# A change to a kernel

A Trainium2 kernel in raw Bass. Each change is traced through the code before it is run; then its result is given, and at the end why.

## The inputs

From the reference program:

~~~python
kernel_name = 'mk_adaln_attn_ffn_d1_seqx_r8_5a3939'
~~~

The reference program's inputs, by name, type and shape:

~~~text
x: float32 [32, 32, 512]
itok_B_0_30: int32 [32]
itok_B_0_7: int32 [32]
L0_cond_weights: float32 [32, 32, 32]
L0_attn_wq: float32 [512, 512]
L0_attn_wk: float32 [512, 512]
L0_attn_wv: float32 [512, 512]
L0_attn_wo: float32 [512, 512]
L0_cond2_W: float32 [512, 512]
L0_cond2_Wr: float32 [8, 512]
L0_cond2_A: float32 [8, 16, 512]
L0_cond2_B: float32 [8, 512, 16]
L0_ffn_up: float32 [16, 32, 128]
L0_ffn_down: float32 [16, 128, 32]
L0_ffn_perm: int32 [512]
~~~

## The kernel

This version passes the check below. Parts that the changes do not touch are left out, as marked.

~~~python
from contextlib import ExitStack
import numpy as np
import concourse.bass as bass
from concourse import mybir
F32 = mybir.dt.float32
F32R = mybir.dt.float32r
I32 = mybir.dt.int32
U32 = mybir.dt.uint32
BF16 = mybir.dt.bfloat16
ALU = mybir.AluOpType
ACT = mybir.ActivationFunctionType
AX_X = mybir.AxisListType.X
P = 128
B, T, D = 32, 32, 512
NH, HD = 32, 16
E, R = 8, 16
FH, FD, FM = 16, 32, 128
LANG_BIAS, SCALING = 5.0, 2.0
KC = D // P
# ... lines 20 to 22 left out
G = TILES // GT
N = GT * P
# ... lines 25 to 31 left out
for _name, _n in [("select", SC * T), ("pair", 2), ("pos", 1), ("expert", E), ("ident", P), ("cos", T), ("sin", T),
                  ("causal", T), ("head", HG), ("half", 2), ("pick", E), ("tie", E * E)]:
# ... lines 34 to 37 left out
def constants(weights):
    p = np.arange(P)
    c = np.zeros((P, CW), np.float32)
# ... lines 41 to 52 left out
    put("half", (p // (2 * T))[:, None] == np.arange(2)[None])
# ... lines 54 to 59 left out
def build(nc, x, xT, who, wq, wk, wv, wo, w2b, wr, wa, up, down, consts, cols, out):
    ctx = ExitStack()
    with ctx:
        def sb(name, shape, dt=F32):
            return ctx.enter_context(nc.sbuf_tensor(name, shape, dt))
        def sem(name):
            return ctx.enter_context(nc.semaphore(name))
# ... lines 67 to 86 left out
        xt = sb("xt", [P, 2, KC, N])
# ... lines 88 to 104 left out
        raw_w2b = [xt[:, r, :, :].rearrange("p c n -> p (c n)")[:, 0:WB] for r in range(2)] + [
# ... lines 106 to 129 left out
        hs = act_flat[:, 2 * N:3 * N]
# ... lines 131 to 148 left out
        zeros = rot[:, 0, 0:P]
# ... lines 150 to 153 left out
        BANKS = {"A": 2, "S": 2, "F": 4}
        rings = {r: [ctx.enter_context(nc.psum_tensor(f"ps_{r}{i}", [P, 512], F32)) for i in range(n)]
                 for r, n in BANKS.items()}
        full = {r: [sem(f"{r}{i}_full") for i in range(n)] for r, n in BANKS.items()}
        free = {r: [sem(f"{r}{i}_free") for i in range(n)] for r, n in BANKS.items()}
        def A(g, k):
            if g == 0:
                return "A", k if k < Q else k - V + 2
            return "A", 8 * g - 6 + k
        def S_at(g):
            return 8 * g if g else 2
        def cond_banks(g):
            if g == 1:
                return [("S", 2 + r) for r in range(2)]
            return [A(g, COND + r) for r in range(2)] + ([("S", r) for r in range(2)] if g == 0 else [])
        def QK(g, i):
            if g == 0:
                return Fi(("Q", "K")[i // 2], i % 2)
            return A(g, (Q, K_)[i // 2] + i % 2)
        def S_scores(g, i):
            if g == G - 1:
                return A(G, i) if i < 2 else ("S", S_at(g) + i - 2)
            if g == 0 and i < 2:
                return Fi("scores", i)
            return "S", S_at(g) + i
        def PVi(g, t):
            if g == G - 1:
                return A(G, 2 + t)
            return "S", S_at(g) + 4 + (2 if g else 1) * t
        def S_down(g, h):
            if g + 1 < G - 1:
                return "S", S_at(g + 1) + 5 + 2 * h
            return "S", S_at(G - 1) + 2 * (g - (G - 2)) + 2 + h
        F_AT = {}
        def f_fill(*names):
            for name in names:
                F_AT[name] = len(F_AT)
        f_fill(("sel",), ("Q", 0), ("Q", 1), ("K", 0), ("K", 1), ("scores", 0),
               ("scores", 1))
        f_fill(("w2", 0), ("w2", 1), ("w2", 2), ("b", 0), ("w2", 3))
        def f_ffn(g):
            f_fill((g, "LR"), (g, "LH"), (g, "W", 0), (g, "LT"))
            if g + 1 < G:
                f_fill((g, "W", 1))
            f_fill((g, "GTR"))
            f_fill(*((g, "UP", r, j) for r in range(2) for j in range(4)))
        for _g in range(G):
            if _g:
                f_ffn(_g - 1)
# ... lines 203 to 209 stand in the diff
            return A(G, 6) if (g, i) == (G - 1, 1) else Fi(g, "W", i)
# ... lines 211 to 217 stand in the diff
            return wsel[:, :, :, :].rearrange("p d r t -> p t r d")[:, GT * g:GT * g + GT, :, :]
        def vz_of(g, t):
            return vz[:, (GT * g + t) % 3, :, :, :]
        def half_at(s, r):
            return r if s == 0 else 1 - r
        def prep(name, k=0):
            return Fi(name, k)
        def wait_rope(eng, g, i):
            if (g, i) == (0, 3):
                eng.wait_ge(roped_v, 1)
            else:
                eng.wait_ge(roped, ropes_to(g, i))
        def wait_kbd(eng, g, t, c):
            s, n = kbd_at[g, t, c]
            eng.wait_ge(s, n)
        COND, Q, K_, V = 0, 2, 4, 6
        def bank(item):
            r, n = item
            return rings[r][n % BANKS[r]]
        def half_of(part, r, cs=slice(0, KC)):
            return xc[:, part, cs, :, P // 2 * r:P // 2 * r + P // 2]
        def by_half(item, chunks=KC):
            return bank(item)[:, 0:chunks * P].rearrange("p (c t n) -> p c t n", c=chunks, t=GT)
        def first_cond(h, r):
            return cond_banks(0)[2 * h + r]
        def wait_free(eng, item):
            r, n = item
            if n >= BANKS[r]:
                eng.wait_ge(free[r][n % BANKS[r]], n // BANKS[r])
        def wait_full(eng, item):
            r, n = item
            eng.wait_ge(full[r][n % BANKS[r]], n // BANKS[r] + 1)
        def wait_read(eng, item):
            r, n = item
            eng.wait_ge(free[r][n % BANKS[r]], n // BANKS[r] + 1)
# ... lines 253 to 258 left out
        def wait_scored(eng, n):
            tile, c = n // KC, n % KC
            if c == KC - 1:
                wait_full(eng, S_scores(tile // GT, 2 * (tile % GT) + 1))
            else:
                eng.wait_ge(scored, (KC - 1) * tile + c + 1)
        def wait_pv(eng, n):
            tile, c = n // 4, n % 4
            if c == 3:
                wait_full(eng, PVi(tile // GT, tile % GT))
            else:
                eng.wait_ge(pv_done, 3 * tile + c + 1)
        def s_full(item):
            return full[item[0]][item[1] % BANKS[item[0]]]
        def s_free(item):
            return free[item[0]][item[1] % BANKS[item[0]]]
        d_x = [sem(f"d_x{g}") for g in range(G)]
        d_cst, d_con, d_ids = sem("d_cst"), sem("d_con"), sem("d_ids")
        zero_ready = sem("zero_ready")
        d_w = {n: sem(f"d_{n}") for n in ("wq", "wk", "wv", "wo", "w2b", "a", "r")}
        d_wq1, d_wq2 = sem("d_wq1"), sem("d_wq2")
        d_xt = [sem(f"d_xt{g}") for g in range(G)]
        d_x1 = [sem(f"d_x1_{g}") for g in range(G)]
        d_up, d_dn = sem("d_up"), sem("d_dn")
        w_hi, w_lo, wo_lo = sem("w_hi"), sem("w_lo"), sem("wo_lo")
        d_out = [sem(f"d_out{g}") for g in range(G)]
        onehot_ready = sem("onehot_ready")
        setup = sem("setup")
        wbd_ready = sem("wbd_ready")
        prep_hi = sem("prep_hi")
        rows_ready = sem("rows_ready")
        d_cols, unperm_ready = sem("d_cols"), sem("unperm_ready")
        y_hi, y_low = sem("y_hi"), sem("y_low")
        xc_hi = sem("xc_hi")
        rot_shuf, rot_sin, roped = sem("rot_shuf"), sem("rot_sin"), sem("roped")
        rot_v, roped_v = sem("rot_v"), sem("roped_v")
        kbd_v, kbd_p, kbd_a, scored = sem("kbd_v"), sem("kbd_p"), sem("kbd_a"), sem("scored")
        maxed, exped = sem("maxed"), sem("exped")
        mask_ready = sem("mask_ready")
        summed, recip, normed, turned = sem("summed"), sem("recip"), sem("normed"), sem("turned")
        pbd_a, pbd_v, pv_done = sem("pbd_a"), sem("pbd_v"), sem("pv_done")
        xc_again = sem("xc_again")
        o_hi = sem("o_hi")
        x1_hi, x1_low = sem("x1_hi"), sem("x1_low")
        gstep, gex_ready = sem("gstep"), sem("gex_ready")
        gap, gexp = sem("gap"), sem("gexp")
        hg_hi, hg_ready = sem("hg_hi"), sem("hg_ready")
        kbd_by = {"a": kbd_a, "p": kbd_p, "v": kbd_v}
        kbd_at, made = {}, {"a": 0, "p": 0, "v": 0}
        def blocks_by(g, engine, *tiles_chunks):
            for t, c in tiles_chunks:
                made[engine] += 1
                kbd_at[g, t, c] = kbd_by[engine], made[engine]
        blocks_by(0, "a", (0, 0), (0, 1), (1, 2))
        blocks_by(0, "v", (0, 2), (0, 3))
        blocks_by(0, "p", (1, 0), (1, 1), (1, 3))
        blocks_by(1, "a", (0, 0), (1, 0))
        blocks_by(1, "v", (0, 2), (1, 2))
        blocks_by(1, "p", (0, 1), (0, 3), (1, 1), (1, 3))
        for _g in range(2, G):
            blocks_by(_g, "v", (0, 0), (0, 2), (1, 0), (1, 2))
            blocks_by(_g, "p", (0, 1), (0, 3), (1, 1), (1, 3))
        x_d = x.rearrange("(g t b) c d -> g (b c) t d", g=G, t=GT)
        out_d = out.rearrange("(g c p) n -> g p c n", g=G, p=P)
        w_d = {"wq": wq, "wk": wk, "wv": wv, "wo": wo}
        block = ctx.enter_context(nc.Block())
        @block.sync
        def _(sp):
            def load_x(g):
                sp.dma_start(xs[:, g % XS, :, :], x_d[g]).then_inc(d_x[g], 16)
            def load_xt(g):
                sp.dma_start(xt[:, g % 2, :, :], xT[g]).then_inc(d_xt[g], 16)
            def load_w(name):
                sp.dma_start(raw[name], w_d[name].rearrange("(c p) k -> p c k", p=P)).then_inc(d_w[name], 16)
            sp.dma_start(cst[:, 0:EARLY], consts[:, 0:EARLY]).then_inc(d_cst, 16)
            load_x(0)
            wq_rows = wq.rearrange("(c p) k -> p c k", p=P)
            sp.dma_start(raw["wq"][:, 0:1, :], wq_rows[:, 0:1, :]).then_inc(d_w["wq"], 16)
            sp.dma_start(raw["wq"][:, 1:2, :], wq_rows[:, 1:2, :]).then_inc(d_wq1, 16)
            sp.dma_start(raw["wq"][:, 2:4, :], wq_rows[:, 2:4, :]).then_inc(d_wq2, 16)
            sp.dma_start(cst[:, EARLY:CW], consts[:, EARLY:CW]).then_inc(d_con, 16)
            load_w("wk")
            load_w("wv")
            load_x(1)
            wait_w(sp, "wk")
            load_w("wo")
            sp.dma_start(raw_a, wa.rearrange("(c p) k -> p c k", p=P)).then_inc(d_w["a"], 16)
            sp.dma_start(upw[:, :, :], up).then_inc(d_up, 16)
            sp.dma_start(dn[:, :, :], down).then_inc(d_dn, 16)
            sp.dma_start(rT[:, :, :], wr.rearrange("(c p) k -> p c k", p=P)).then_inc(d_w["r"], 16)
            for it in cond_banks(0):
                wait_full(sp, it)
            load_x(2)
            for it in cond_banks(1):
                wait_full(sp, it)
            load_x(3)
            wait_full(sp, prep("w2", KC - 1))
            load_xt(0)
            load_xt(1)
            for r in range(2):
                wait_full(sp, A(2, COND + r))
            sp.dma_start(col_no, cols).then_inc(d_cols, 16)
            for g in range(G - 1):
                for i in range(2):
                    wait_read(sp, WOi(g, i))
                sp.dma_start(out_d[g], xt[:, g % 2, :, :]).then_inc(d_x1[g], 16)
                if g + 2 < G:
                    sp.wait_ge(d_x1[g], 16)
# ... lines 367 to 378 stand in the diff
                for c in range(KC):
                    pool.indirect_dma_start(out=raw_w2b[c], out_offset=None, in_=w2b,
                                            in_offset=bass.IndirectOffsetOnAxis(
                                                ap=permc[:, c:c + 1].bitcast(U32), axis=0)
                                            ).then_inc(d_w["w2b"], 16)
            def rope(g, i):
                dst = (qr, kr)[i // 2][:, 2 * (i % 2):2 * (i % 2) + 2, :].rearrange("p c (b d) -> p (c b) d", d=T)
                rv = rot_of(g, i).rearrange("p c (b d) -> p (c b) d", d=T)
                pool.wait_ge(rot_shuf, ropes_to(g, i))
                pool.tensor_tensor(rv, rv, con("sin").unsqueeze(1).to_broadcast([P, 2 * N // T, T]),
                                   ALU.mult).then_inc(rot_sin, 1)
                pool.wait_ge(rot_sin, ropes_to(g, i))
                wait_read(pool, QK(g, i))
                pool.tensor_tensor(dst, dst, rv, ALU.add).then_inc(roped, 1)
            def k_blocks(g, t, c):
                n = 8 * g + 4 * t + c
                wait_rope(pool, g, 2 + c // 2)
                if g:
                    wait_scored(pool, n - GT * KC)
                kv = kr[:, c, P * t:P * t + P].rearrange("p (b s) -> p b s", b=BT)
                pool.tensor_tensor(
                    kbd[:, t, c, :, :].rearrange("p b (h s) -> p b h s", h=HG),
                    kv.unsqueeze(2).to_broadcast([P, BT, HG, T]),
                    con("head").unsqueeze(1).unsqueeze(3).to_broadcast([P, BT, HG, T]),
                    ALU.mult).then_inc(kbd_p, 1)
            def again(g):
                if g:
                    wait_read(pool, cond_banks(g)[0])
                else:
                    for h in range(2):
                        wait_read(pool, first_cond(h, 0))
                for part in range(2):
                    pool.tensor_copy(half_of(part, 2), half_of(part, 0)).then_inc(xc_again, 1)
            def wo_half(h):
                rows = slice(2 * h, 2 * h + 2)
# ... lines 414 to 416 left out
            def add_rows(g, *cs):
                if cs[0] == 0:
                    pool.wait_ge(rows_ready, G - 1)
                    pool.wait_ge(d_x1[g], 16)
                for c in cs:
                    wait_read(pool, S_down(g, c // 2))
                    pool.indirect_dma_start(out=out, out_offset=bass.IndirectOffsetOnAxis(
                                                ap=row_at[:, g, c:c + 1], axis=0),
                                            in_=y[:, c, :], in_offset=None, compute_op=ALU.add
                                            ).then_inc(d_out[g], 16)
# ... lines 427 to 472 left out
        def _(pe):
            def mm3(dst, hi_l, lo_l, hi_r, lo_r, start, stop, skip=False):
                pe.matmul(dst, hi_l, hi_r, start=start, stop=False, skip_group_check=skip)
                pe.matmul(dst, hi_l, lo_r, start=False, stop=False, skip_group_check=skip)
                return pe.matmul(dst, lo_l, hi_r, start=False, stop=stop, skip_group_check=skip)
            def prep_w2(k):
# ... lines 479 to 482 left out
                last.then_inc(s_full(it), 1)
            def prep_b():
# ... lines 485 to 488 left out
                last.then_inc(s_full(it), 1)
            def select():
                it = Fi("sel")
                for j in range(BT):
                    at = slice(T * j, T * j + T)
                    last = pe.matmul(bank(it)[at, 0:SC * T], onehot[:, at], wst[:, :],
                                     start=True, stop=True, skip_group_check=True)
                last.then_inc(s_full(it), 1)
            def first_conds():
                pe.wait_ge(d_x[0], 16)
                pe.wait_ge(wbd_ready, 1)
                for c in range(KC):
                    for t in range(GT):
                        for r in range(2):
                            it = first_cond(c // 2, r)
                            rows = slice(P // 2 * r, P // 2 * r + P // 2)
                            at = P * (c % 2) + P // 2 * t
                            last = pe.matmul(bank(it)[:, at:at + P // 2], xs[rows, 0, t, P * c:P * c + P],
                                             wbd[rows, t, :, :], start=True, stop=True, skip_group_check=True)
                            if t == GT - 1 and c % 2:
                                last.then_inc(s_full(it), 1)
            def cond(g, t):
# ... lines 511 to 516 left out
                for c in range(KC):
                    for r, it in enumerate(its):
                        rows = slice(P // 2 * r, P // 2 * r + P // 2)
                        at = P * c + P // 2 * t
                        last = pe.matmul(bank(it)[:, at:at + P // 2], xs[rows, g % XS, t, P * c:P * c + P],
                                         wbd[rows, t, :, :], start=True, stop=True, skip_group_check=True)
                        if t == GT - 1 and c == KC - 1:
                            last.then_inc(s_full(it), 1)
            def first_q():
# ... lines 526 to 529 left out
                for k in range(KC):
# ... lines 531 to 534 left out
                    for i, it in enumerate(its):
# ... lines 536 to 541 left out
                        if k == KC - 1:
                            last.then_inc(s_full(it), 1)
            def qk(g, name, i):
# ... lines 545 to 559 left out
                last.then_inc(s_full(it), 1)
            def v(g, t):
                it = A(g, V + t)
# ... lines 563 to 566 left out
                for k in range(KC):
                    if g == 0 and t == 0 and k % 2 == 0:
                        wait_w(pe, "wv", k // 2 + 1)
                    for r in range(2):
                        at, half = slice(P // 2 * r, P // 2 * r + P), slice(D // 2 * r, D // 2 * r + D // 2)
                        last = mm3(bank(it)[:, half], xc[:, 0, k, t, at], xc[:, 1, k, t, at],
                                   W[:, 0, k, half], W[:, 1, k, half], r == 0 and k == 0, r == 1 and k == KC - 1,
                                   skip=True)
                last.then_inc(s_full(it), 1)
            def scores(g, t):
# ... lines 577 to 581 left out
                for r, it in enumerate(its):
                    rows = slice(P // 2 * r, P // 2 * r + T)
                    pe.matmul(bank(it)[:, :], ident_b[rows, :, :],
                              mask_b[rows, :].unsqueeze(1).to_broadcast([T, NH // 2, T]),
                              start=True, stop=False, skip_group_check=True)
                wait_rope(pe, g, 3)
                for c in range(KC):
                    wait_kbd(pe, g, t, c)
                    for b in range(BT):
                        at = P * t + T * b
                        s, q = divmod(b, 2)
                        for r in range(2):
                            rows = slice(P // 2 * r, P // 2 * r + P // 2)
                            strip = T * (2 * half_at(s, r) + q)
                            last = pe.matmul(bank(its[s])[strip:strip + T, P * c:P * c + P],
                                             qr[rows, c, at:at + T], kbd[rows, t, c, b, :], start=False, stop=True,
                                             skip_group_check=True)
                        if c == KC - 1 and q:
                            last.then_inc(s_full(its[s]), 1)
                    if c < KC - 1:
                        last.then_inc(scored, 1)
            def pv(g, t, c):
                it = PVi(g, t)
                if c == 0:
                    wait_free(pe, it)
                    wait_read(pe, A(g, V + t))
# ... lines 608 to 613 left out
                for k in (2 * (c % 2), 2 * (c % 2) + 1):
                    at = P * k + P // 2 * s
                    for j in range(4):
                        last = pe.matmul(bank(it)[32 * j:32 * j + 32, at:at + P // 2],
                                         vz_of(g, t)[:, 4 * k + j, 2 * s:2 * s + 2, :],
                                         pbd_of(g, t, s)[:, 4 * k + j, :], start=True, stop=True,
                                         skip_group_check=True)
                last.then_inc(pv_done if c < KC - 1 else s_full(it), 1)
            def wo_proj(g, i):
# ... lines 623 to 633 left out
                last.then_inc(s_full(it), 1)
            def router(g):
                it = Fi(g, "LR")
# ... lines 637 to 639 left out
                for k in range(KC):
                    last = pe.matmul(bank(it)[T * k:T * k + T, 0:N], rT[:, k, :], xt[:, g % 2, k, :],
                                     start=True, stop=True, skip_group_check=True)
                last.then_inc(s_full(it), 1)
            def lora_down(g, i):
                it = Fi(g, "LH")
# ... lines 646 to 651 left out
                if i == 1:
                    last.then_inc(s_full(it), 1)
            def turn_logits(g):
                it = Fi(g, "LT")
                wait_free(pe, it)
                wait_read(pe, Fi(g, "LR"))
# ... lines 658 to 660 left out
                last.then_inc(s_full(it), 1)
            def turn_gates(g):
                it = Fi(g, "GTR")
# ... lines 664 to 668 left out
                last.then_inc(s_full(it), 1)
# ... lines 670 to 677 left out
            def experts_lora(g, i):
                it = Wi(g, i)
                pe.wait_ge(hg_ready, g + 1)
                for h in range(2):
                    c = 2 * i + h
                    last = mm3(bank(it)[:, N * h:N * h + N], bT[:, 0, P * c:P * c + P], bT[:, 1, P * c:P * c + P],
                               hg[:, 0, :], hg[:, 1, :], False, h == 1, skip=True)
                last.then_inc(s_full(it), 1)
            def ffn_up(g, r):
                wait_read(pe, Wi(g, r))
                for c in (2 * r, 2 * r + 1):
                    for j in range(4):
                        it = Fi(g, "UP", r, j)
                        if c % 2 == 0:
                            wait_free(pe, it)
                        at = slice(FD * j, FD * j + FD)
                        last = pe.matmul(bank(it)[:, N * (c % 2):N * (c % 2) + N], upw[at, c, :], x2[at, c, :],
                                         start=True, stop=True)
                        if c % 2:
                            last.then_inc(s_full(it), 1)
            def ffn_down(g, c):
                alone = g == G - 1 and c // 2 == 1
                it = Y_chunk(c) if alone else S_down(g, c // 2)
                at = 0 if alone else N * (c % 2)
                if at == 0:
                    wait_free(pe, it)
                for j in range(4):
                    if c % 2 == 0:
                        wait_read(pe, Fi(g, "UP", c // 2, j))
                for j in range(4):
                    last = pe.matmul(bank(it)[32 * j:32 * j + 32, at:at + N],
                                     dn[:, 4 * c + j, :], act[:, c // 2, j, c % 2, :],
                                     start=True, stop=True)
                if c % 2 or alone:
                    last.then_inc(s_full(it), 1)
            def unpermute(c, part, i, first=False, last=False):
# ... lines 714 to 736 stand in the diff
            v(0, 0)
            v(0, 1)
            cond(1, 0)
            cond(1, 1)
            pe.wait_ge(d_con, 16)
            pe.wait_ge(d_w["w2b"], 16 * KC)
            prep_w2(0)
            prep_w2(1)
            scores(0, 0)
            scores(0, 1)
            for g in range(G):
                more = g + 1 < G
                if g:
                    router(g - 1)
                    lora_down(g - 1, 0)
                    lora_down(g - 1, 1)
                    if more:
                        experts_base(g - 1, 0)
                        turn_logits(g - 1)
                    else:
                        turn_logits(g - 1)
                        experts_base(g - 1, 0)
                    experts_base(g - 1, 1)
                    experts_base(g - 1, 2)
                    if not more:
                        turn_gates(g - 1)
                    experts_base(g - 1, 3)
                if more:
                    qk(g + 1, "wq", 0)
# ... lines 766 to 821 left out
                    scores(g + 1, 0)
                wo_proj(g, 0)
                wo_proj(g, 1)
                if more:
                    scores(g + 1, 1)
                if g == 0:
                    wait_read(pe, prep("w2", KC - 1))
                    wait_read(pe, prep("b"))
                    wait_w(pe, "a", 1)
                    pe.wait_ge(d_w["r"], 16)
                    pe.wait_ge(d_up, 16)
                    pe.wait_ge(d_dn, 16)
            ffn_down(G - 2, 2)
            ffn_down(G - 2, 3)
            router(G - 1)
            lora_down(G - 1, 0)
            turn_logits(G - 1)
            lora_down(G - 1, 1)
            experts_base(G - 1, 0)
            experts_base(G - 1, 1, (0, 1))
            turn_gates(G - 1)
            experts_base(G - 1, 1, (2, 3))
            experts_base(G - 1, 2, (0,))
            experts_lora(G - 1, 0)
            experts_base(G - 1, 2, (1, 2, 3))
            ffn_up(G - 1, 0)
            experts_base(G - 1, 3)
            experts_lora(G - 1, 1)
            ffn_down(G - 1, 0)
            ffn_down(G - 1, 1)
# ... lines 852 to 867 stand in the diff
                unpermute(3, 0, i)
                pe.wait_ge(y_low, 1)
                unpermute(2, 1, i)
                pe.wait_ge(y_low, 2)
                unpermute(3, 1, i, last=True)
        @block.scalar
        def _(sc):
            def copy(dst, src):
                return sc.activation(dst, src, ACT.Copy)
            def w_his(name, src, dst, landed, halves=(0, 1)):
                for h, got in enumerate(landed):
                    if h not in halves:
                        continue
                    if got is not None:
                        sc.wait_ge(got, 16)
                    rows = slice(KC // len(landed) * h, KC // len(landed) * h + KC // len(landed))
                    copy(dst[:, 0, rows, :], src[:, rows, :]).then_inc(w_hi, 1)
            def blocks(g):
                wait_read(sc, Fi("sel"))
                for it in cond_banks(g - 1):
                    wait_full(sc, it)
                for b in range(2):
                    i = sc.activation(wbd[:, :, b, :].rearrange("p t (r d) -> p t r d", r=BT), wsel_of(g), ACT.Copy,
                                      scale=con("pair")[:, b:b + 1])
                i.then_inc(wbd_ready, 1)
            def masks():
                sc.wait_ge(d_con, 16)
                copy(mask_b[:, :], con("causal")).then_inc(mask_ready, 1)
                for r in range(2):
                    rows = slice(P // 2 * r, P // 2 * r + T)
                    copy(ident_b[rows, :, :], con("ident")[rows, rows].unsqueeze(1).to_broadcast([T, BT, T])
                         ).then_inc(mask_ready, 1)
            def turned_hi(it, dst):
                wait_full(sc, it)
                copy(dst, bank(it)[:, :]).then_inc(prep_hi, 1)
            def cond_hi(g, r):
                it = cond_banks(g)[r]
                wait_full(sc, it)
# ... lines 906 to 915 left out
            def first_cond_hi(h, r):
                it = first_cond(h, r)
                wait_full(sc, it)
                sc.activation(half_of(0, r, slice(2 * h, 2 * h + 2)), by_half(it, 2), ACT.Copy).then_inc(xc_hi, 1)
            def v_out(g, t):
                it = A(g, V + t)
# ... lines 922 to 925 left out
                sc.activation(vz_of(g, t)[:, :, 0:4:3, :], heads, ACT.Copy, scale=con("half")[:, 0:1])
                for r in range(2):
                    last = sc.activation(vz_of(g, t)[:, :, 2 - r, :], heads[:, :, r, :], ACT.Copy,
                                         scale=con("half")[:, 1:2])
# ... lines 930 to 941 left out
            def h_out(g):
                it = Fi(g, "LH")
                wait_full(sc, it)
                copy(hs, bank(it)[:, 0:N]).then_inc(s_free(it), 1)
# ... lines 946 to 959 left out
            def gelu(g, r):
                for j in range(4):
                    it = Fi(g, "UP", r, j)
# ... lines 963 to 972 left out
            def y_out(g, i):
                it = S_down(g, i)
                wait_full(sc, it)
                if g:
                    sc.wait_ge(d_out[g - 1], 16 * KC)
                copy(y[:, 2 * i:2 * i + 2, :], bank(it)[:, :].rearrange("p (c n) -> p c n", n=N)
                     ).then_inc(s_free(it), 1)
            def y_his(i):
                wait_full(sc, WOi(G - 1, 1))
                split_hi(S_down(G - 1, i), y2[:, 0, 2 * i:2 * i + 2, :], y_hi)
            def y_hi_chunk(c):
                it = Y_chunk(c)
                wait_full(sc, it)
                copy(y2[:, 0, c, :], bank(it)[:, 0:N]).then_inc(y_hi, 1)
            def o_out(g, t):
                if g + 1 < G:
                    wait_full(sc, A(g + 1, V + t))
                split_hi(PVi(g, t), attn[:, 0, :, t, :], o_hi)
            def x1_out(g, i):
                wait_read(sc, WOi(g, i))
                copy(x1[:, 0, 2 * i:2 * i + 2, :], xt[:, g % 2, 2 * i:2 * i + 2, :]).then_inc(x1_hi, 1)
# ... lines 994 to 1062 left out
                    probs_block(g, 0, 1)
                    exp(g, 2)
                    exp(g, 3)
                    gelu_table(g - 1)
                    o_out(g, 0)
                    x2_out(g - 1, 0)
                    x2_out(g - 1, 1)
                    probs_block(g, 1, 0)
                    gelu(g - 1, 0)
                    o_out(g, 1)
                    gelu(g - 1, 1)
                    y_out(g - 1, 0)
                    exp_table()
                if more:
                    exp(g + 1, 0)
                    exp(g + 1, 1)
                x1_out(g, 0)
                if g + 2 < G:
                    wait_full(sc, WOi(g, 1))
                    cond_hi(g + 2, 0)
                x1_out(g, 1)
                if g + 2 < G:
                    cond_hi(g + 2, 1)
            y_out(G - 2, 1)
            gate_exp(G - 1)
            h_out(G - 1)
            gelu_table(G - 1)
            x2_out(G - 1, 0)
            gelu(G - 1, 0)
            y_his(0)
# ... lines 1093 to 1098 stand in the diff
            def step(ins):
                steps[0] += 1
                ins.then_inc(setup, 1)
                ve.wait_ge(setup, steps[0])
            def split_lo(it, hi, lo, s_hi, n_hi):
                ve.wait_ge(s_hi, n_hi)
                src = bank(it)[:, 0:hi.free_size()]
                if len(hi.shape) == 3:
                    src = src.rearrange("p (c n) -> p c n", n=hi.shape[-1])
                wait_full(ve, it)
                ve.tensor_tensor(lo, src, hi.bitcast(F32), ALU.subtract).then_inc(s_free(it), 1)
            def w_los(name, src, dst, n, halves=(0, 1)):
                for h in halves[:n]:
                    rows = slice(KC // n * h, KC // n * h + KC // n)
                    ve.wait_ge(w_hi, W_AT[name] + h + 1)
                    ve.tensor_tensor(dst[:, 1, rows, :], src[:, rows, :], dst[:, 0, rows, :].bitcast(F32),
                                     ALU.subtract).then_inc(w_lo, 1)
            def w2_los(*ks):
                for k in ks:
                    split_lo(prep("w2", k), WT["w2"][:, 0, k, :], WT["w2"][:, 1, k, :], prep_hi,
                             k + 1 if k < KC - 1 else KC + 1)
            def cond_lo(g, r):
                it = cond_banks(g)[r]
                ve.wait_ge(xc_hi, GT * g + r + 3)
                wait_full(ve, it)
                ve.tensor_tensor(half_of(1, r), by_half(it), half_of(0, r).bitcast(F32), ALU.subtract
                                 ).then_inc(s_free(it), 1)
            def first_cond_lo(h, r):
                it = first_cond(h, r)
                cs = slice(2 * h, 2 * h + 2)
                ve.wait_ge(xc_hi, 2 * h + r + 1)
                wait_full(ve, it)
                ve.tensor_tensor(half_of(1, r, cs), by_half(it, 2), half_of(0, r, cs).bitcast(F32), ALU.subtract
                                 ).then_inc(s_free(it), 1)
            def turn_selected():
                it = Fi("sel")
# ... lines 1135 to 1137 left out
            def blocks(g):
                wait_read(ve, Fi("sel"))
# ... lines 1140 to 1145 left out
            def rope(g, i):
# ... lines 1147 to 1155 left out
                half = HD // 2
                order = [(j + half) if j % HD < half else (j - half) for j in range(32)]
# ... lines 1158 to 1162 left out
                if (g, i) == (0, 3):
# ... lines 1164 to 1169 left out
                    ve.tensor_tensor(dst, dst, rv, ALU.add).then_inc(roped_v, 1)
# ... lines 1171 to 1190 left out
            def sums(g, i):
                n = 4 * g + i
                ve.wait_ge(exped, n + 1)
                ve.tensor_reduce(sm[:, i, :], pr[:, i, :, :], AX_X, ALU.add).then_inc(summed, 1)
# ... lines 1195 to 1210 left out
            def add_x(g, i):
                it = WOi(g, i)
                half = xt[:, g % 2, 2 * i:2 * i + 2, :]
                wait_full(ve, it)
                ve.wait_ge(d_xt[g], 16)
                ve.tensor_tensor(half, bank(it)[:, :].rearrange("p (c n) -> p c n", n=N), half, ALU.add
                                 ).then_inc(s_free(it), 1)
            def x1_lo(g, i):
                at = slice(2 * i, 2 * i + 2)
                ve.wait_ge(x1_hi, 2 * g + i + 1)
                ve.tensor_tensor(x1[:, 1, at, :], xt[:, g % 2, at, :], x1[:, 0, at, :].bitcast(F32), ALU.subtract
                                 ).then_inc(x1_low, 1)
            def unpermuter():
                wait_full(ve, A(G - 1, Q + 1))
                ve.wait_ge(d_cols, 16)
                for c in range(KC):
                    ve.tensor_scalar(unperm[:, c, :], col_no, permf[:, c:c + 1], None, ALU.is_equal
                                     ).then_inc(unperm_ready, 1)
            def y_lo_half():
                split_lo(S_down(G - 1, 0), y2[:, 0, 0:2, :], y2[:, 1, 0:2, :], y_hi, 1)
            def y_lo_chunk(c):
                it = Y_chunk(c)
                ve.wait_ge(y_hi, c)
                wait_full(ve, it)
                ve.tensor_tensor(y2[:, 1, c, :], bank(it)[:, 0:N],
                                 y2[:, 0, c, :].bitcast(F32), ALU.subtract).then_inc(y_low, 1)
            def x2_second():
                it = Wi(G - 1, 1)
                wait_full(ve, it)
                ve.tensor_copy(x2[:, 2:4, :], bank(it)[:, :].rearrange("p (c n) -> p c n", n=N)
# ... lines 1241 to 1249 stand in the diff
                wait_full(ve, it)
                ve.tensor_copy(lg, bank(it)[:, 0:N]).then_inc(s_free(it), 1)
            gsteps = [0]
            def gate(ins):
                gsteps[0] += 1
                ins.then_inc(gstep, 1)
                ve.wait_ge(gstep, gsteps[0])
            def gates_top(g):
                it = Fi(g, "LT")
                wide = [P, GT, E]
                def w(v):
                    return v.unsqueeze(2).to_broadcast(wide)
                wait_full(ve, it)
                ve.tensor_tensor(L, bank(it)[:, 0:GT * E].rearrange("p (t e) -> p t e", t=GT),
                                 bias[:, GT * g:GT * g + GT, :], ALU.add).then_inc(s_free(it), 1)
                wait_read(ve, it)
                gate(ve.tensor_reduce(m1, L, AX_X, ALU.max))
                ve.tensor_tensor(odds, L, w(m1), ALU.subtract).then_inc(gap, 1)
                pairs = [P, GT, E, E]
                gate(ve.tensor_tensor(over, L.unsqueeze(2).to_broadcast(pairs), L.unsqueeze(3).to_broadcast(pairs),
                                      ALU.subtract))
                tie = con("tie").rearrange("p (e f) -> p e f", e=E).unsqueeze(1).to_broadcast(pairs)
                gate(ve.tensor_tensor(over, over, tie, ALU.is_ge))
                gate(ve.tensor_reduce(rank, over, AX_X, ALU.add))
            def gates_out(g):
                ve.wait_ge(gexp, g + 1)
                gate(ve.scalar_tensor_tensor(out=top, in0=rank, scalar=1.5, in1=odds, op0=ALU.is_lt, op1=ALU.mult))
                gate(ve.tensor_reduce(total, top, AX_X, ALU.add))
                gate(ve.reciprocal(inverse, total))
                for t in range(GT):
                    last = ve.tensor_scalar(gex[:, t, :, :], top[:, t, :].unsqueeze(2).to_broadcast([P, E, R]),
                                            inverse[:, t:t + 1], SCALING, ALU.mult, ALU.mult)
                last.then_inc(gex_ready, 1)
            def gate_h(g):
                it = Fi(g, "GTR")
                wait_full(ve, it)
                wait_read(ve, Fi(g, "LH"))
                ve.tensor_tensor(hgf, bank(it)[:, 0:N], hs, ALU.mult).then_inc(s_free(it), 1)
# ... lines 1288 to 1304 left out
            def rows_at():
                step(ve.tensor_copy(permf, permc[:, :]))
                for g in range(G - 1):
                    ve.tensor_scalar(row_at[:, g, :], permc[:, :], 1.0, float(D * g), ALU.mult, ALU.add
                                     ).then_inc(rows_ready, 1)
            ve.memset(zeros, 0.0).then_inc(zero_ready, 1)
# ... lines 1311 to 1399 left out
                    rows_at()
                    o_lo(0, 1)
                    split_lo(prep("b"), bT[:, 0, :], bT[:, 1, :], prep_hi, KC)
                    w2_los(3)
                if more:
                    max_shift(g + 1, 0)
                    max_shift(g + 1, 1)
                if g == 0:
                    w_los("a", raw_a, aT, 1)
                add_x(g, 0)
                if more:
                    sums(g + 1, 0)
                x1_lo(g, 0)
                if g + 2 == G:
                    sums(G - 1, 1)
                add_x(g, 1)
                if g + 2 < G:
                    cond_lo(g + 2, 0)
                if g + 2 == G:
                    turn(G - 1, 0)
                if g + 1 == G:
                    logits_out(g)
                x1_lo(g, 1)
                if g + 2 < G:
                    cond_lo(g + 2, 1)
            gates_top(G - 1)
            gates_out(G - 1)
            gate_h(G - 1)
            unpermuter()
            x2_second()
# ... lines 1430 to 1437 stand in the diff
    a = {n: np.asarray(inputs[n]) for n in inputs}
    a["xT"] = a["x"].reshape(G, N, KC, P).transpose(0, 3, 2, 1)
    heads = np.array([(16 * r + 4 * c + h) * HD + d for c in range(KC) for r in range(2) for h in range(HG)
                      for d in range(HD)])
    seq_at = (BT * np.arange(TILES)[None] + (np.arange(P) // T)[:, None])
    of_row = np.broadcast_to(a["itok_B_0_30"].reshape(TILES, BT).T.reshape(1, B), (P, B))
    matrix_at = np.where(np.arange(P)[:, None] // T == np.arange(BT)[None], np.arange(P)[:, None] % T, -1).astype(np.int32)
    a["ids"] = np.concatenate([of_row, a["itok_B_0_7"][seq_at], a["L0_ffn_perm"].reshape(KC, P).T,
                               matrix_at], axis=1)
    a["L0_cond_weights"] = a["L0_cond_weights"].reshape(T, T, BT, SC).transpose(2, 0, 3, 1).reshape(P, SC * T)
    for n in ("L0_attn_wq", "L0_attn_wk"):
        a[n] = a[n][heads].T
    a["L0_attn_wv"] = a["L0_attn_wv"].T
    pairs = np.array([(16 * r + 4 * c + j) * HD + d for c in range(KC) for j in range(4) for r in range(2)
                      for d in range(HD)])
    a["L0_attn_wo"] = a["L0_attn_wo"].T[pairs]
    a["L0_cond2_Wr"] = np.pad(a["L0_cond2_Wr"].T, ((0, 0), (0, T - E)))
    a["L0_cond2_A"] = a["L0_cond2_A"].reshape(E * R, D).T
    a["w2b"] = np.concatenate([a["L0_cond2_W"], a["L0_cond2_B"].transpose(1, 0, 2).reshape(D, E * R)], axis=1)
    a["L0_ffn_up"] = a["L0_ffn_up"].reshape(KC, 4, FD, FM).transpose(1, 2, 0, 3).reshape(P, KC, FM)
    a["L0_ffn_down"] = a["L0_ffn_down"].transpose(1, 0, 2)
    return a
def kernel(**inputs):
    import concourse.bacc as _bacc
    from concourse.bass_utils import run_bass_kernel_spmd as _run
    nc = _bacc.Bacc("TRN2", target_bir_lowering=False, num_devices=1,
                     dynamic_dma_scratch_size=4096)
    arrays, args = {}, []
    def give(name, a):
        a = np.ascontiguousarray(a)
# ... lines 1468 to 1478 left out
~~~

## The check

Each version is built for the chip and then run in the instruction-level simulator with its race detector on. The run must end, and the outputs must be finite and agree with the reference within bounds. A version can fail by a data race, a semaphore race, a deadlock, NaN or inf, wrong values, a read of memory that it has not written, or a refusal by the build. The simulator fills memory that was never written with NaN and refuses most reads of bytes that still belong to an earlier tile.

## Change 1, to the kernel above

~~~diff
--- before.py
+++ after.py
@@ -203,7 +203,7 @@
             if _g + 1 < G:
                 f_fill((_g, "WO", 0), (_g, "WO", 1))
         f_ffn(G - 1)
-        f_fill((G - 1, "UN", 1))
+        f_fill((G - 1, "UN", 1), (G - 1, "UN", 2))
         def Fi(*name):
             return "F", F_AT[name]
         def Wi(g, i):
@@ -211,7 +211,8 @@
         def WOi(g, i):
             return A(G, 4 + i) if g == G - 1 else Fi(g, "WO", i)
         def UNi(i):
-            return Fi(G - 1, "UN", 1) if i else A(G, 8)
+            return Fi(G - 1, "UN", i) if i else A(G, 8)
+        UN_CHUNKS = ((0, 1), (2,), (3,))
         def Y_chunk(c):
             return A(G, 7) if c == KC - 1 else S_down(G - 1, c // 2)
         def wsel_of(g):
@@ -367,12 +368,11 @@
                     sp.wait_ge(x1_low, 2 * g + 2)
                     wait_full(sp, Fi(g, "LR"))
                     load_xt(g + 2)
-            for i in range(2):
-                at = slice(2 * i, 2 * i + 2)
+            for i, at in ((0, slice(0, 2)), (1, slice(2, 3))):
                 wait_read(sp, UNi(i))
                 sp.dma_start(out_d[G - 1][:, at, :], xt[:, (G - 1) % 2, at, :]).then_inc(d_out[G - 1], 16)
             for g in range(G):
-                sp.wait_ge(d_out[g], 16 * KC if g < G - 1 else 16 * 2)
+                sp.wait_ge(d_out[g], 16 * KC if g < G - 1 else 16 * 3)
         @block.gpsimd
         def _(pool):
             def perm_rows():
@@ -714,23 +714,23 @@
                 it = UNi(i)
                 if first:
                     wait_free(pe, it)
-                for h in range(2):
-                    o = 2 * i + h
+                for h, o in enumerate(UN_CHUNKS[i]):
                     ins = pe.matmul(bank(it)[:, N * h:N * h + N], unperm[:, c, P * o:P * o + P], y2[:, part, c, :],
-                                    start=first and h == 0, stop=last and h == 1, skip_group_check=True)
+                                    start=first and h == 0,
+                                    stop=last and o == UN_CHUNKS[i][-1], skip_group_check=True)
                 if last:
                     ins.then_inc(s_full(it), 1)
             def idle_products(n, into):
                 for _ in range(n):
-                    pe.matmul(into[:, 0:P], zeros, zeros, start=True, stop=True)
+                    pe.matmul(into[:, 0:P // 2], zeros, zeros[:, 0:P // 2], start=True, stop=True)
             pe.wait_ge(zero_ready, 1)
-            idle_products(6, rings["S"][0])
+            idle_products(9, rings["S"][0])
             pe.wait_ge(d_cst, 16)
             pe.wait_ge(onehot_ready, 1)
             select()
-            idle_products(3, rings["S"][0])
+            idle_products(4, rings["S"][0])
             first_conds()
-            idle_products(2, rings["F"][3])
+            idle_products(3, rings["F"][3])
             first_q()
             qk(0, "wk", 0)
             qk(0, "wk", 1)
@@ -852,16 +852,16 @@
             ffn_up(G - 1, 1)
             pe.wait_ge(unperm_ready, KC)
             pe.wait_ge(y_hi, 1)
-            for i in range(2):
+            for i in range(3):
                 unpermute(0, 0, i, first=True)
                 unpermute(1, 0, i)
             wait_read(pe, S_down(G - 1, 0))
-            for i in range(2):
+            for i in range(3):
                 unpermute(0, 1, i)
                 unpermute(1, 1, i)
             ffn_down(G - 1, 2)
             ffn_down(G - 1, 3)
-            for i in range(2):
+            for i in range(3):
                 pe.wait_ge(y_hi, 2)
                 unpermute(2, 0, i)
                 pe.wait_ge(y_hi, 3)
@@ -1093,6 +1093,8 @@
             gelu(G - 1, 1)
             for c in (2, 3):
                 y_hi_chunk(c)
+            wait_read(sc, UNi(2))
+            sc.dma_start(out_d[G - 1][:, KC - 1:KC, :], xt[:, (G - 1) % 2, KC - 1:KC, :]).then_inc(d_out[G - 1], 16)
         @block.vector
         def _(ve):
             steps = [0]
@@ -1241,9 +1243,10 @@
                                ).then_inc(s_free(it), 1)
             def add_ffn(i):
                 it = UNi(i)
-                half = xt[:, (G - 1) % 2, 2 * i:2 * i + 2, :]
+                cs = UN_CHUNKS[i]
+                part = xt[:, (G - 1) % 2, cs[0]:cs[-1] + 1, :]
                 wait_full(ve, it)
-                ve.tensor_tensor(half, bank(it)[:, :].rearrange("p (c n) -> p c n", n=N), half, ALU.add
+                ve.tensor_tensor(part, bank(it)[:, 0:N * len(cs)].rearrange("p (c n) -> p c n", n=N), part, ALU.add
                                  ).then_inc(s_free(it), 1)
             def logits_out(g):
                 it = Fi(g, "LR")
@@ -1430,8 +1433,8 @@
             y_lo_half()
             y_lo_chunk(2)
             y_lo_chunk(3)
-            add_ffn(0)
-            add_ffn(1)
+            for i in range(3):
+                add_ffn(i)
 _INS = ["x", "xT", "ids", "L0_attn_wq", "L0_attn_wk", "L0_attn_wv", "L0_attn_wo", "w2b",
         "L0_cond2_Wr", "L0_cond2_A", "L0_ffn_up", "L0_ffn_down"]
 def laid_out(inputs):
~~~

### Trace

1. The hunks in order.
- F ring: a fill for ("UN", 2) is added after ("UN", 1).
- `UNi(i)` gives A(G,8), UN1 or UN2; `UN_CHUNKS = ((0,1),(2,),(3,))`.
- SP: stores chunks 0:2 and 2:3; the last `d_out[G-1]` wait goes from 32 to 48.
- PE `unpermute`: loops over `UN_CHUNKS[i]`; start and stop flags follow.
- PE `idle_products`: output and moving operand 64 columns wide; counts 9, 4, 3.
- PE tail: three `range(3)` loops.
- ScalarE: `wait_read(sc, UNi(2))`, then a DMA of chunk 3 on `d_out[G-1]`.
- VectorE `add_ffn`: `part` and the bank slice follow `UN_CHUNKS`; three calls.

2. Shapes. `bank(it)[:, :].rearrange("p (c n) -> p c n", n=N)` fills two chunks of `y` from 512 columns, so N = 256 and GT = 2. B·T = 1024 tokens give 8 tiles, so G = 4, matching `load_x(0)` to `load_x(3)`.

3. F indices. sel 0, Q 1-2, K 3-4, scores 5-6, w2/b 7-11. g=0: WO 12-13. `f_ffn(0)`: LR 14, LH 15, W0 16, LT 17, W1 18, GTR 19, UP 20-27. WO(1) 28-29. `f_ffn(1)` 30-43. WO(2) 44-45. `f_ffn(2)` 46-59. No WO for g=3. `f_ffn(3)`: LR 60, LH 61, W0 62, LT 63, no W1, GTR 64, UP(0,j) 65-68, UP(1,j) 69-72. UN1 = 73, UN2 = 74. With four banks UN1 is bank 1 and UN2 is bank 2. The new entry is appended last, so every earlier index is unchanged.

4. Is bank 2 free when UN2 starts? Its previous user is index 70, UP(3,1,1). `wait_free(pe, UN2)` waits `free[F][2] >= 74 // 4 = 18`. Bank 2 holds indices 2, 6, ..., 70, which is 18 uses, so the wait is for the release of index 70. Does that release come? `ffn_down(G-1, 2)` runs `wait_read(pe, Fi(g,"UP",1,j))` for all j; for j=1 that is `free[F][2] >= 70 // 4 + 1 = 18`, the same value. The increment sits in `gelu`, whose body is left out, but the count 18 is fixed by that printed wait, and the release of 70 has to follow the read of that bank.

5. Can the earlier position of that wait close a cycle? It now stands after `ffn_up(G-1, 1)`, `unperm_ready >= 4` and `y_hi >= 1`, before `wait_read(pe, S_down(G-1,0))`. ScalarE order: `gelu(G-1,0)`, `y_his(0)`, further lines, `gelu(G-1,1)`, `y_hi_chunk(2)`, `y_hi_chunk(3)`. `gelu(G-1,1)` needs the full counts of UP(1,j), raised by `ffn_up(G-1,1)`, which PE issued before this wait. UN1's wait is `free[F][1] >= 73 // 4 = 18`, the release of index 69, j=0 of the same `gelu` call; UN2 needs j=1, the next trip of `for j in range(4)`. That trip depends on a bank already filled. Nothing on ScalarE before it waits for an unpermute, so PE moves on.

6. Full and free counts for UN2. `wait_full(ve, UN2)` waits `full[F][2] >= 19`. Eighteen earlier fills plus `ins.then_inc(s_full(it), 1)` in `unpermute(3, 1, 2, last=True)` give 19. `add_ffn(2)` raises `free[F][2]` to 19; `wait_read(sc, UNi(2))` waits `74 // 4 + 1 = 19`. For UN1: full 19, free 19 on bank 1. Each value has one increment that reaches it.

7. Accumulation. i=0: h=0,o=0 columns 0:256, h=1,o=1 columns 256:512; start on h=0 only, stop at o==1. i=1: one matmul per call into columns 0:256 with `unperm[:, c, 256:384]`; start at (c=0, part 0), stop at (c=3, part 1). i=2: the same with `unperm[:, c, 384:512]`. Each bank gets eight (c, part) terms: (0,0),(1,0),(0,1),(1,1),(2,0),(3,0),(2,1),(3,1). The three groups lie in A bank 0 (index 8·4−6+8 = 34), F bank 1 and F bank 2. The Trainium skill, "PSUM — Partial Sum Buffer", states that a first matmul clears written-bits only in its own bank, and warns of two open groups in one bank. Between them run `ffn_down(3,2)` into S and `ffn_down(3,3)` into A(G,7) = index 33, A bank 1. No start lands in any of the three open banks.

8. Operand readiness for i=2. `y2[:,0,0:2]` is covered by `y_hi >= 1`; `y2[:,1,0:2]` by `wait_read(pe, S_down(G-1,0))`; chunks 2 and 3 by `y_hi >= 2, 3` and `y_low >= 1, 2`, repeated in every trip. `unperm` is covered by `unperm_ready >= KC`. The third trip passes the same waits at once.

9. `add_ffn`. i=0: `xt[:,1,0:2,:]`, bank 0:512 as [128,2,256]. i=1: `xt[:,1,2:3,:]`, bank 0:256 as [128,1,256]. i=2: `xt[:,1,3:4,:]`, likewise. One PSUM input, one SBUF input, fp32; only columns that the matmuls wrote are read. The three writes are disjoint. Their ordering after `add_x(3,1)` and `x1_lo(3,1)` goes through `gate` waits on VectorE and through `wait_full`, exactly the chain that chunks 2 and 3 had under the old `add_ffn(1)`, now through banks 1 and 2. While VectorE reads bank 1, PE writes bank 2, a different bank.

10. The stores. SP: after free A0, chunks 0:2; after free F1 = 19, chunk 2. ScalarE: after free F2 = 19, chunk 3. Each wait is met by the completion increment of the `add_ffn` that wrote the source. The DRAM destinations `out_d[3][:, at, :]` are disjoint. ACT is a legal HWDGE queue for a plain fp32 copy, per the Trainium skill, "DMA: Bandwidth & Descriptors". The neighbour before is `y_hi_chunk(3)`, whose increment PE needs and which precedes the wait, so no cycle forms.

11. Is `d_out[3]` a semaphore race with three DMAs from two queues? The only waits on it: SP's `>= 48`; `y_out(g)` waits `d_out[g-1]` with g at most 2, and `add_rows` covers g < 3. The same skill page warns that partial counts on a shared semaphore can pass early; 48 is the full sum of three increments of 16, so only all three together meet it. Whether the simulator objects to one semaphore raised from both the SP and ACT queues, the Trainium skill does not say.

12. `idle_products`. `zeros` is [128,128] stationary, `zeros[:, 0:64]` moving, output [128,64]: consistent. `zeros` is written by `ve.memset` before `zero_ready`. The extra products go to S0 before `first_conds` and to F3 before `first_q`, all on PE with full row tiles, and matmuls complete in program order. First-cond banks are A0, A1, S0, S1; the S0 idles precede their writes, and F3 is first filled by K0 (index 3) afterwards. No reader touches those banks at those points, and each later fill opens with its own start. No new SBUF or PSUM is allocated.

13. Weighing. No step found a fault: counts close at 18/19 and 48, flags are right, no cycle appears. The riskiest new access is PE's first write to F bank 2 for UN2, closed by `wait_free(pe, it)` at 18, followed by the ScalarE store, closed by `wait_read(sc, UNi(2))`. The residual risk is the semaphore shared across two DMA queues. The version is expected to pass.

Verdict before the run: it passes the check (chance of passing: 87 in 100).

### Result

The version passed the check. It also gave the right result on a Trainium2 chip.

## Why change 1 passed

A near version failed with a data race:

~~~text
PsumBankConflict: PSUM bank conflict (core 0): DVE READ(ps_F1) and the earlier PE WRITE(ps_F1) both use PSUM bank 5, partitions 0-31, and nothing orders them: the earlier instruction is PE instruction #1880 and engine DVE is only synchronized with PE instructions through #1876.
Prior Instruction I-2580 :  PE Matmult out=[dt.float32@ps_F1_set+256:[[512, 128], [1, 256]]] in=[dt.float32r@xc_set+1792:[[3072, 128], [1, 256]], dt.float32r@wqT_set+1920:[[4096, 128], [1, 128]]] start_tensor_calc=False stop_tensor_calc=True tile_size=(128, 128) tile_position=(0, 0)  update:S[F1_full]++1
[cut]
~~~

From that version to this one (the hunks that bear on the fault; 3 others are left out):

~~~diff
--- before.py
+++ after.py
@@ -204,5 +204,5 @@
                 f_fill((_g, "WO", 0), (_g, "WO", 1))
         f_ffn(G - 1)
-        f_fill((G - 1, "UN", 1))
+        f_fill((G - 1, "UN", 1), (G - 1, "UN", 2))
         def Fi(*name):
             return "F", F_AT[name]
@@ -212,5 +212,6 @@
             return A(G, 4 + i) if g == G - 1 else Fi(g, "WO", i)
         def UNi(i):
-            return Fi(G - 1, "UN", 1) if i else A(G, 8)
+            return Fi(G - 1, "UN", i) if i else A(G, 8)
+        UN_CHUNKS = ((0, 1), (2,), (3,))
         def Y_chunk(c):
             return A(G, 7) if c == KC - 1 else S_down(G - 1, c // 2)
@@ -712,14 +711,14 @@
                 if c % 2 or alone:
                     last.then_inc(s_full(it), 1)
-            def unpermute(c, part, i, first=False, last=False, hs=(0, 1)):
+            def unpermute(c, part, i, first=False, last=False):
                 it = UNi(i)
                 if first:
                     wait_free(pe, it)
-                for h in hs:
-                    o = 2 * i + h
+                for h, o in enumerate(UN_CHUNKS[i]):
                     ins = pe.matmul(bank(it)[:, N * h:N * h + N], unperm[:, c, P * o:P * o + P], y2[:, part, c, :],
-                                    start=first and h == 0, stop=last and h == 1, skip_group_check=True)
+                                    start=first and h == 0,
+                                    stop=last and o == UN_CHUNKS[i][-1], skip_group_check=True)
                 if last:
-                    ins.then_inc(s_full(it) if h else third_full, 1)
+                    ins.then_inc(s_full(it), 1)
             def idle_products(n, into):
                 for _ in range(n):
@@ -854,25 +853,22 @@
             pe.wait_ge(unperm_ready, KC)
             pe.wait_ge(y_hi, 1)
-            for i in range(2):
+            for i in range(3):
                 unpermute(0, 0, i, first=True)
                 unpermute(1, 0, i)
             wait_read(pe, S_down(G - 1, 0))
-            for i in range(2):
+            for i in range(3):
                 unpermute(0, 1, i)
                 unpermute(1, 1, i)
             ffn_down(G - 1, 2)
             ffn_down(G - 1, 3)
-            pe.wait_ge(y_hi, 2)
-            unpermute(2, 0, 0)
-            pe.wait_ge(y_hi, 3)
-            unpermute(3, 0, 0)
-            pe.wait_ge(y_low, 1)
-            unpermute(2, 1, 0)
-            pe.wait_ge(y_low, 2)
-            unpermute(3, 1, 0, last=True)
-            for h in range(2):
-                for part in range(2):
-                    unpermute(2, part, 1, hs=(h,))
-                    unpermute(3, part, 1, last=part == 1, hs=(h,))
+            for i in range(3):
+                pe.wait_ge(y_hi, 2)
+                unpermute(2, 0, i)
+                pe.wait_ge(y_hi, 3)
+                unpermute(3, 0, i)
+                pe.wait_ge(y_low, 1)
+                unpermute(2, 1, i)
+                pe.wait_ge(y_low, 2)
+                unpermute(3, 1, i, last=True)
         @block.scalar
         def _(sc):
@@ -1248,17 +1244,9 @@
             def add_ffn(i):
                 it = UNi(i)
-                half = xt[:, (G - 1) % 2, 2 * i:2 * i + 2, :]
+                cs = UN_CHUNKS[i]
+                part = xt[:, (G - 1) % 2, cs[0]:cs[-1] + 1, :]
                 wait_full(ve, it)
-                ve.tensor_tensor(half, bank(it)[:, :].rearrange("p (c n) -> p c n", n=N), half, ALU.add
+                ve.tensor_tensor(part, bank(it)[:, 0:N * len(cs)].rearrange("p (c n) -> p c n", n=N), part, ALU.add
                                  ).then_inc(s_free(it), 1)
-            def add_chunk(c):
-                it = UNi(1)
-                chunk = xt[:, (G - 1) % 2, c, :]
-                if c == KC - 1:
-                    wait_full(ve, it)
-                else:
-                    ve.wait_ge(third_full, 1)
-                ve.tensor_tensor(chunk, bank(it)[:, N * (c % 2):N * (c % 2) + N], chunk, ALU.add
-                                 ).then_inc(summed_out, 1)
             def logits_out(g):
                 it = Fi(g, "LR")
@@ -1446,7 +1434,6 @@
             y_lo_chunk(2)
             y_lo_chunk(3)
-            add_ffn(0)
-            add_chunk(2)
-            add_chunk(3)
+            for i in range(3):
+                add_ffn(i)
 _INS = ["x", "xT", "ids", "L0_attn_wq", "L0_attn_wk", "L0_attn_wv", "L0_attn_wo", "w2b",
         "L0_cond2_Wr", "L0_cond2_A", "L0_ffn_up", "L0_ffn_down"]
~~~

The change stores chunk 2 of the last group while TensorE still finishes chunk 3, so VectorE reads one result while matmuls write the other. That is where it could most easily have broken. `f_fill((G - 1, "UN", 1), (G - 1, "UN", 2))` and `UN_CHUNKS = ((0, 1), (2,), (3,))` put chunk 2 at F index 73 (`ps_F1`) and chunk 3 at index 74 (`ps_F2`). `add_ffn(i)` reads a bank only after `wait_full(ve, it)`, which that bank's last matmul meets.

The near version kept both chunks in `UNi(1)`, index 73. `add_chunk(2)` waited only `third_full >= 1`, raised after the h=0 matmuls, and read columns 0:256. Four h=1 matmuls then still wrote columns 256:512. The message names this pair: a DVE read of `ps_F1` against I-2580, which writes `ps_F1_set+256` and increments `F1_full`. DVE was ordered through #1876 and the writer is #1880, a gap of those four matmuls.

The rule comes from the Trainium skill, "PSUM — Partial Sum Buffer", and the message agrees: two engines on one bank and quadrant collide even on disjoint columns. The near version on a chip: not run. Before the change, `add_ffn(1)` read the shared bank only after `wait_full`, which followed both chunks.

The trace in hindsight. The forecast was right. Step 9 decided it: VectorE reads F bank 1 while PE writes bank 2, and each bank is read only behind its own `wait_full`, with indices 73 and 74 from step 3 and counts 18 and 19 from steps 4 and 6, all of which recount. One detail of step 5 is false and harmless: no further lines stand between `y_his(0)` and `gelu(G - 1, 1)`, which follows it directly at line 1093. Steps 4 and 5 rested on the left-out body of `gelu` for the release of index 70; step 12 rested on left-out lines for readers of the idle banks. The pass settles step 11's doubt: `d_out[3]`, raised from SP and ScalarE and waited at 48, drew no objection. Step 13 ranked the first write to bank 2 as riskiest; the near version points to the read in step 9.

To carry over. When a PSUM result is split so that one part is read early while TensorE still writes the other, check that the parts lie in different banks, or that the read waits for the bank's last matmul. Disjoint columns of one bank on the same partitions do not separate them.
